# A change to a kernel

A Trainium2 kernel in raw Bass. Each change is traced through the code before it is run; then its result is given, and at the end why.

## The inputs

From the reference program:

~~~python
kernel_name = 'mk_decoder_postln_d1_seqx_r8_62f7e4'
~~~

The reference program's inputs, by name, type and shape:

~~~text
x: float32 [32, 128, 128]
ctx_1024: float32 [32, 128, 128]
mask_BxS2_ik1: int32 [32, 128]
L0_attn_ln1_g: float32 [128]
L0_attn_ln1_b: float32 [128]
L0_attn_ln2_g: float32 [128]
L0_attn_ln2_b: float32 [128]
L0_attn_ln3_g: float32 [128]
L0_attn_ln3_b: float32 [128]
L0_attn_w_pot: float32 [128, 2]
L0_attn_b_pot: float32 [2]
L0_attn_w_bk: float32 [2, 128]
L0_attn_b_bk: float32 [128]
L0_attn_w_qkv: float32 [128, 1536]
L0_attn_b_qkv: float32 [1536]
L0_attn_w_out: float32 [512, 128]
L0_attn_b_out: float32 [128]
L0_attn_w_ff1: float32 [128, 512]
L0_attn_b_ff1: float32 [512]
L0_attn_w_ff2: float32 [512, 128]
L0_attn_b_ff2: float32 [128]
L0_xattn_Wq: float32 [128, 128]
L0_xattn_bq: float32 [128]
L0_xattn_Wk: float32 [128, 128]
L0_xattn_bk: float32 [128]
L0_xattn_Wv: float32 [128, 128]
L0_xattn_bv: float32 [128]
L0_xattn_Wo: float32 [128, 128]
L0_xattn_bo: float32 [128]
L0_ffn_Wr: float32 [8, 128]
L0_ffn_W1: float32 [8, 512, 128]
L0_ffn_b1: float32 [8, 512]
L0_ffn_W2: float32 [8, 128, 512]
L0_ffn_b2: float32 [8, 128]
~~~

## The kernel

This version passes the check below. Parts that the changes do not touch are left out, as marked.

~~~python
from contextlib import ExitStack
import numpy as np
import concourse.bass as bass
from concourse import mybir
F32 = mybir.dt.float32
BF16 = mybir.dt.bfloat16
I32 = mybir.dt.int32
ALU = mybir.AluOpType
ACT = mybir.ActivationFunctionType
AX = mybir.AxisListType
P = 128
SEQS = 32
T = 4
G = SEQS // T
GT = T * P
HEADS, HD = 8, 64
PAIRS = HEADS // 2
XH, XD = 16, 8
XC = XH // 4
FF = 512
FC = FF // P
EXP = 8
ETA, DT, GAMMA_FLOOR, EPS = 0.1, 0.01, 0.1, 1e-5
XSCALE = XD ** -0.5
MASKED = -100.0
CL = 8
CN = P // CL
FAR = 1.0e5
JOBS = (
# ... lines 30 to 46 left out
NB = 8
BANK = {name: n % NB for n, name in enumerate(JOBS)}
NTH = {name: n // NB for n, name in enumerate(JOBS)}
PER_GROUP = [sum(1 for b in BANK.values() if b == n) for n in range(NB)]
def bass_decoder(nc, A):
    ctx = ExitStack()
    with ctx:
        def sb(name, shape, dt=F32):
            return ctx.enter_context(nc.sbuf_tensor(name, shape, dt))
        def sem(name):
            return ctx.enter_context(nc.semaphore(name))
        bank = [ctx.enter_context(nc.psum_tensor(f"bank{n}", [P, 512], F32)) for n in range(NB)]
# ... lines 59 to 62 left out
        after = sb("after", [P, P])
# ... lines 64 to 85 left out
        w_out = sb("w_out", [P, PAIRS, P])
        b_out_bc = sb("b_out_bc", [P, P])
        w_ff1 = sb("w_ff1", [P, FF])
        b_ff1, bg_ff1 = sb("b_ff1", [P, FC]), sb("bg_ff1", [P, FC])
        w_ff2 = sb("w_ff2", [P, FC, P])
        b_ff2_bc = sb("b_ff2_bc", [P, P])
        wq_pad, wk_pad = sb("wq_pad", [P, XC, P]), sb("wk_pad", [P, XC, P])
        bq_pad, bk_pad = sb("bq_pad", [P, XC]), sb("bk_pad", [P, XC])
        q_ones, k_ones = sb("q_ones", [P, XC]), sb("k_ones", [P, XC])
        wv_t, wo_t = sb("wv_t", [P, P]), sb("wo_t", [P, P])
        bv_col, bo_row = sb("bv_col", [P, 1]), sb("bo_row", [1, P])
        bo_bc = sb("bo_bc", [P, P])
        wr_t = sb("wr_t", [P, EXP])
        w1_t = sb("w1_t", [P, EXP, FF])
        b1_c = sb("b1_c", [P, EXP, FC])
        w2_t = sb("w2_t", [P, EXP, FC, P])
        b2_r = sb("b2_r", [EXP, P])
        minus_half = sb("minus_half", [P, SEQS])
        gamma = sb("gamma", [P, SEQS])
        green = sb("green", [P, 2, SEQS])
        vpad = sb("vpad", [P, T, XH, 32])
        negmax = [sb(f"negmax{n}", [P, 4, 32]) for n in range(2)]
# ... lines 108 to 120 left out
        Y = sb("Y", [2 * SEQS, CL + 2, 2, 2, CN])
# ... lines 122 to 124 left out
        C = sb("C", [2 * SEQS, CN, 2, 2, 4])
        Cs = sb("Cs", [2 * SEQS, CN, 16])
        cmax, crec = sb("cmax", [2 * SEQS, CN]), sb("crec", [2 * SEQS, CN])
        S = sb("S", [2 * SEQS, CN + 1, 4])
# ... lines 129 to 131 left out
        Z = sb("Z", [2 * SEQS, CL + 1, 4, CN])
# ... lines 133 to 141 left out
        den = sb("den", [P, 2, SEQS])
        ga, gb = sb("ga", [P, SEQS]), sb("gb", [P, SEQS])
        ctx.close()
        ctx = group_ctx
        xbk = sb("xbk", [P, T, P])
        x1 = sb("x1", [P, T, P])
        xf = sb("xf", [P, T, P])
        x1b = sb("x1b", [P, T, P])
        x2 = sb("x2", [P, T, P])
        xsum = sb("xsum", [P, T, P])
        xn = sb("xn", [P, T, P])
        xnT = sb("xnT", [P, GT])
        stats = sb("stats", [P, T, 6])
        mv = sb("mv", [P, T, 2])
        vare = sb("vare", [P, T])
        rstd = sb("rstd", [P, T])
        qT, kT = sb("qT", [P, PAIRS, GT]), sb("kT", [P, PAIRS, GT])
        cumg = sb("cumg", [P, T, P])
        decay = sb("decay", [P, T, P])
        mix = sb("mix", [P, 2, 4 * XC * P])
        pT = [mix[:, n, :].rearrange("p (i c n) -> p i c n", i=4, c=XC) for n in range(2)]
        v_sb = mix[:, 0, :].rearrange("p (t n) -> p t n", t=T)
        at = [mix[:, 1, n * GT * 2:(n + 1) * GT * 2].rearrange("p (r a n) -> p r a n", r=2, a=PAIRS)
              for n in range(2)]
        hebT = [sb(f"hebT{n}", [P, PAIRS, P]) for n in range(2)]
        hT = [sb(f"hT{n}", [P, FC, GT]) for n in range(2)]
        ctxT = sb("ctxT", [P, GT])
        xa, xab = sb("xa", [P, T, P]), sb("xab", [P, T, P])
        qp, kp = qT, kT
        qp_b, kp_b = sb("qp_b", [P, XC, GT], BF16), sb("kp_b", [P, XC, GT], BF16)
        qm = [sb(f"qm{n}", [P, XC, P]) for n in range(2)]
        cT = [sb(f"cT{n}", [P, XC, P]) for n in range(2)]
        rsum = sb("rsum", [P, T, XH])
        cx = sb("cx", [P, T, XH, XD])
        cxT = sb("cxT", [P, GT])
        xb = sb("xb", [P, T, P])
        top8 = sb("top8", [P, T, 8])
        lg = sb("lg", [P, T, EXP])
        keep = sb("keep", [P, T, EXP])
        lsh = sb("lsh", [P, T, EXP])
        lex = sb("lex", [P, T, EXP])
        wraw = sb("wraw", [P, T, EXP])
        wsum, wrec = sb("wsum", [P, T]), sb("wrec", [P, T])
        gate = sb("gate", [P, T, EXP])
        gateT = sb("gateT", [EXP, GT])
        acc = sb("acc", [P, T, P])
        out_sb = sb("out_sb", [P, T, P])
        full = [sem(f"bank{n}_full") for n in range(NB)]
        free = [sem(f"bank{n}_drained") for n in range(NB)]
        pre_loaded = sem("pre_loaded")
        x_loaded = [sem(f"x_loaded{q}") for q in range(4)]
        weights_loaded = sem("weights_loaded")
        ctx_loaded = sem("ctx_loaded")
        zseq_loaded = sem("zseq_loaded")
        mask_loaded, maskb_ready = sem("mask_loaded"), sem("maskb_ready")
# ... lines 197 to 214 left out
        cumg_ready = sem("cumg_ready")
        sum_ready = sem("sum_ready")
        bn_ready = sem("bn_ready")
        mv_ready = sem("mv_ready")
        vare_ready = sem("vare_ready")
        rstd_ready = sem("rstd_ready")
        xn_ready = sem("xn_ready")
        x1b_ready, xf_ready, xsum_ready, xab_ready = (
            sem("x1b_ready"), sem("xf_ready"), sem("xsum_ready"), sem("xab_ready"))
        qpb_ready, kpb_ready = sem("qpb_ready"), sem("kpb_ready")
        negmax_ready = sem("negmax_ready")
        rsum_ready = sem("rsum_ready")
        lsh_ready, lex_ready, gate_link, gate_ready = (
            sem("lsh_ready"), sem("lex_ready"), sem("gate_link"), sem("gate_ready"))
        dve_held, pool_held = sem("dve_held"), sem("pool_held")
        LN2, LN3, LNA, LNB, LNC = range(5)
        NLN = 5 * T
        def take(pe, g, name):
            b = BANK[name]
            pe.wait_ge(free[b], g * PER_GROUP[b] + NTH[name] + 1)
            return bank[b]
        def filled(eng, g, name):
            b = BANK[name]
            eng.wait_ge(full[b], g * PER_GROUP[b] + NTH[name] + 1)
            return bank[b]
        def drained(eng, g, name):
            b = BANK[name]
            eng.wait_ge(free[b], g * PER_GROUP[b] + NTH[name] + 2)
        block = ctx.enter_context(nc.Block())
        PRE_LOADS = [
# ... lines 245 to 248 left out
        LOADS = [
# ... lines 250 to 254 left out
            (w_bk_bc[:, 1, :], A["w_bk"][1:2, :].broadcast_to([P, P])),
            (b_bk_bc[:, :], A["b_bk"].broadcast_to([P, P])),
            (w_qkv[:, :], A["w_qkv"]), (b_qk[:, :], A["b_qk"]), (b_v_row[:, :], A["b_v"]),
            (w_out[:, :, :], A["w_out"]), (b_out_bc[:, :], A["b_out"].broadcast_to([P, P])),
            (w_ff1[:, :], A["w_ff1"]), (b_ff1[:, :], A["b_ff1"]), (w_ff2[:, :, :], A["w_ff2"]),
            (b_ff2_bc[:, :], A["b_ff2"].broadcast_to([P, P])),
            (wq_pad[:, :, :], A["wq_pad"]), (wk_pad[:, :, :], A["wk_pad"]),
            (bq_pad[:, :], A["bq_pad"]), (bk_pad[:, :], A["bk_pad"]),
            (q_ones[:, :], A["q_ones"]), (k_ones[:, :], A["k_ones"]),
            (wv_t[:, :], A["wv_t"]), (wo_t[:, :], A["wo_t"]), (bv_col[:, :], A["bv"]),
            (bo_row[:, :], A["bo"]), (wr_t[:, :], A["wr_t"]), (w1_t[:, :, :], A["w1_t"]),
            (b1_c[:, :, :], A["b1"]), (w2_t[:, :, :, :], A["w2_t"]), (b2_r[:, :], A["b2"]),
        ]
        @block.sync
        def _(sp):
            for dst, src in PRE_LOADS:
                sp.dma_start(dst, src).then_inc(pre_loaded, 16)
            for q in range(4):
                sp.dma_start(x_all[:, 8 * q:8 * q + 8, :],
                             A["x"][:, 8 * q:8 * q + 8, :]).then_inc(x_loaded[q], 16)
            sp.wait_ge(zrow_copied, G)
            for n in range(2):
                sp.dma_start(zpot_seq[SEQS * n:SEQS * n + SEQS, :],
                             zpot_row[n:n + 1, :].rearrange("a (s p) -> a s p", p=P)
                             ).then_inc(zseq_loaded, 16)
            sp.wait_ge(green_ready, 1)
            sp.dma_start(ctxT[:, :], A["ctxT"][:, 0:GT]).then_inc(ctx_loaded, 16)
            sp.dma_start(mask_i[:, :], A["mask"][:, 0:GT]).then_inc(mask_loaded, 16)
            with sp.Fori(0, G - 1) as g:
                filled(sp, g, "cv")
                sp.dma_start(ctxT[:, :], A["ctxT"][:, bass.ds(g * GT + GT, GT)]).then_inc(ctx_loaded, 16)
                sp.dma_start(mask_i[:, :], A["mask"][:, bass.ds(g * GT + GT, GT)]).then_inc(mask_loaded, 16)
                sp.wait_ge(xn_ready, g * NLN + NLN)
                sp.dma_start(A["out"][:, bass.ds(g * T, T), :], out_sb[:, :, :]).then_inc(out_stored, 16)
                sp.wait_ge(out_stored, g * 16 + 16)
                sp.sem_inc(out_free, 1)
            sp.wait_ge(xn_ready, G * NLN)
            sp.dma_start(A["out"][:, SEQS - T:SEQS, :], out_sb[:, :, :]).then_inc(out_stored, 16)
            sp.wait_ge(out_stored, 16 * G)
        @block.scalar
        def _(act):
            for dst, src in LOADS:
                act.dma_start(dst, src).then_inc(weights_loaded, 16)
            for n in range(G):
                act.wait_ge(zrow_mm, n + 1)
                nc.scalar.activation(zpot_row[:, n * GT:(n + 1) * GT], bank[n % 2][0:2, :],
                                     ACT.Copy).then_inc(zrow_copied, 1)
            act.wait_ge(z_ready, 1)
            nc.scalar.activation(zabs[:, :], zpot[:, 1, :], ACT.Abs).then_inc(abs_done, 1)
            act.wait_ge(abs_done, 1)
            nc.scalar.activation(zln[:, :], zabs[:, :], ACT.Exp, scale=-1.0).then_inc(exp_done, 1)
            act.wait_ge(exp_done, 1)
            nc.scalar.activation(zabs[:, :], zln[:, :], ACT.Ln, bias=1.0).then_inc(zln_ready, 1)
            act.wait_ge(bias_ready, 4)
            act.wait_ge(folded, 9)
            with act.Fori(0, G) as g:
                def drain(name, dst, func=ACT.Copy, bias=None, scale=1.0, src=None):
                    b = filled(act, g, name)
                    src_ap = b[:, :] if src is None else src(b)
                    kw = {} if bias is None else {"bias": bias}
                    nc.scalar.activation(dst, src_ap, func, scale=scale, **kw).then_inc(
                        free[BANK[name]], 1)
                drain("xh2T", xnT[:, :])
                drain("decay", decay[:, :, :].rearrange("p t n -> p (t n)"), ACT.Exp, scale=-DT)
                for p in range(PAIRS):
                    drain(f"q{p}", qT[:, p, :], ACT.Identity, bias=bg_qk[:, p:p + 1])
                for t in range(T):
                    drain(f"hpv{t}", hebT[t % 2][:, :, :].rearrange("p a n -> p (a n)"))
                drain("cv", vpad[:, :, :, 0:XD].rearrange("p t h d -> p (t h) d"),
                      src=lambda b: b[:, :].rearrange("p (n d) -> p n d", d=XD))
                drain("xh3T", xnT[:, :])
                for c in range(FC):
                    drain(f"ff1c{c}", hT[0][:, c, :], ACT.Gelu_apprx_tanh, bias=bg_ff1[:, c:c + 1])
                drain("xaT", xnT[:, :])
                for c in range(XC):
                    drain(f"qp{c}", qp[:, c, :], ACT.Identity, bias=bq_pad[:, c:c + 1])
                for t in range(T):
                    for i in range(4):
                        drain(f"st{t}i{i}", pT[t % 2][:, i, :, :].rearrange("p c n -> p (c n)"), ACT.Exp)
                    drain(f"xpv{t}", cT[t % 2][:, :, :].rearrange("p c n -> p (c n)"))
                drain("cxT", cxT[:, :])
                drain("xbT", xnT[:, :])
                act.wait_ge(lsh_ready, g + 1)
                nc.scalar.activation(lex[:, :, :], lsh[:, :, :], ACT.Exp).then_inc(lex_ready, 1)
                drain("wT", gateT[:, :], src=lambda b: b[0:EXP, :])
                for e in range(EXP):
                    for c in range(FC):
                        drain(f"h{e}c{c}", hT[e % 2][:, c, :], ACT.Gelu, bias=b1_c[:, e, c:c + 1])
        @block.gpsimd
        def _(pool):
            nc.gpsimd.memset(ones[:, :], 1.0).then_inc(pool_const, 1)
            nc.gpsimd.memset(mean_w[:, :], 1.0 / P).then_inc(pool_const, 1)
            nc.gpsimd.memset(minus_half[:, :], -0.5).then_inc(pool_const, 1)
            nc.gpsimd.memset(Y[:, 0:2, :, :, :], 0.0).then_inc(pool_const, 1)
            nc.gpsimd.memset(S[:, 0, :], 0.0).then_inc(pool_const, 1)
            nc.gpsimd.memset(vpad[:, :, :, :], 0.0).then_inc(pool_const, 1)
            for n in range(2):
                nc.gpsimd.memset(negmax[n][:, :, :], 0.0).then_inc(pool_const, 1)
            pool.wait_ge(pool_const, 8)
            nc.gpsimd.memset(Y[:, 0, 0, 0, :], 1.0).then_inc(pool_const, 1)
            nc.gpsimd.memset(Y[:, 1, 1, 0, :], 1.0).then_inc(pool_const, 1)
            nc.gpsimd.memset(S[:, 0, 2:3], 1.0).then_inc(pool_const, 1)
            nc.gpsimd.memset(vpad[:, :, :, XD:XD + 1], 1.0).then_inc(pool_const, 1)
            pool.wait_ge(mv1_ready, 1)
            nc.gpsimd.tensor_scalar(rstd1[:, :], mv1[:, :, 1], EPS, None, ALU.add).then_inc(vare1_ready, 1)
            pool.wait_ge(vare1_ready, 1)
            nc.gpsimd.tensor_tensor(rstd1[:, :], rstd1[:, :], minus_half[:, :], ALU.pow
                                    ).then_inc(rstd1_ready, 1)
            pool.wait_ge(weights_loaded, 16 * len(LOADS))
            nc.gpsimd.tensor_copy(ident_b[:, :], ident[:, :]).then_inc(folded, 1)
            nc.gpsimd.tensor_copy(future_b[:, :], future[:, :]).then_inc(folded, 1)
            nc.gpsimd.tensor_copy(pos_only_b[:, :], pos_only[:, :]).then_inc(folded, 1)
            pool.wait_ge(green_ready, 1)
            for q in range(4):
                pool.wait_ge(x_loaded[q], 16)
            with pool.Fori(0, G) as g:
                def ln_scale(stage, t):
                    n = stage * T + t
                    pool.wait_ge(mv_ready, g * NLN + n + 1)
                    pool.sem_inc(pool_held, 1)
                    nc.gpsimd.tensor_scalar(vare[:, t:t + 1], mv[:, t, 1:2], EPS, None, ALU.add
                                            ).then_inc(vare_ready, 1)
                    pool.wait_ge(vare_ready, g * NLN + n + 1)
                    nc.gpsimd.tensor_tensor(rstd[:, t:t + 1], vare[:, t:t + 1], minus_half[:, 0:1],
                                            ALU.pow).then_inc(rstd_ready, 1)
                pool.wait_ge(mask_loaded, g * 16 + 16)
                pool.sem_inc(pool_held, 1)
                nc.gpsimd.tensor_copy(mask_b[:, :], mask_i[:, :]).then_inc(maskb_ready, 1)
                nc.gpsimd.tensor_tensor(
                    xbk[:, :, :], x_all[:, bass.ds(g * T, T), :],
# ... lines 385 to 389 left out
                    ln_scale(LN2, t)
                nc.gpsimd.tensor_tensor(
                    x1b[:, :, :], x1[:, :, :],
                    b_out_bc[:, :].unsqueeze(1).broadcast_to([P, T, P]), ALU.add).then_inc(x1b_ready, 1)
                nc.gpsimd.tensor_tensor(
                    xf[:, :, :], x_all[:, bass.ds(g * T, T), :],
                    b_ff2_bc[:, :].unsqueeze(1).broadcast_to([P, T, P]), ALU.add).then_inc(xf_ready, 1)
                for t in range(T):
                    ln_scale(LN3, t)
                for c in range(XC):
                    drained(pool, g, f"kp{c}")
                    pool.sem_inc(pool_held, 1)
                    nc.gpsimd.tensor_copy(kp_b[:, c, :], kp[:, c, :]).then_inc(kpb_ready, 1)
                pool.wait_ge(xf_ready, g + 1)
                nc.gpsimd.tensor_tensor(xsum[:, :, :], xf[:, :, :], x2[:, :, :], ALU.add
                                        ).then_inc(xsum_ready, 1)
                for t in range(T):
                    ln_scale(LNA, t)
                for c in range(XC):
                    drained(pool, g, f"qp{c}")
                    pool.sem_inc(pool_held, 1)
                    nc.gpsimd.tensor_copy(qp_b[:, c, :], qp[:, c, :]).then_inc(qpb_ready, 1)
                nc.gpsimd.tensor_tensor(
                    xab[:, :, :], xa[:, :, :],
                    bo_bc[:, :].unsqueeze(1).broadcast_to([P, T, P]), ALU.add).then_inc(xab_ready, 1)
                for t in range(T):
                    ln_scale(LNB, t)
                for t in range(T):
                    ln_scale(LNC, t)
        @block.vector
        def _(dve):
# ... lines 421 to 461 left out
            def link(ins):
                links[0] += 1
                ins.then_inc(scan_link, 1)
                dve.wait_ge(scan_link, links[0])
# ... lines 466 to 513 left out
            def v3(buf):
                return buf[:, :].rearrange("p (c j) -> p c j", j=CL)
# ... lines 516 to 541 left out
            nc.vector.scalar_tensor_tensor(out=bq_pad[:, :], in0=bq_pad[:, :], scalar=XSCALE, in1=q_ones[:, :],
                                           op0=ALU.mult, op1=ALU.add).then_inc(folded, 1)
            nc.vector.tensor_tensor(bk_pad[:, :], bk_pad[:, :], k_ones[:, :], ALU.add).then_inc(folded, 1)
            nc.vector.tensor_scalar(lnb_cols[:, 1, :], ones[:, :], ln2_b[:, 0:1], None, ALU.mult
                                    ).then_inc(lnb_ready, 1)
# ... lines 547 to 556 left out
            nc.vector.tensor_copy(bo_bc[:, :], bank[4][:, 0:P]).then_inc(bias_ready, 1)
            nc.vector.tensor_scalar(w_qkv[:, :], w_qkv[:, :], ln2_g[:, 0:1], None, ALU.mult).then_inc(folded, 1)
            nc.vector.tensor_scalar(w_ff1[:, :], w_ff1[:, :], ln3_g[:, 0:1], None, ALU.mult).then_inc(folded, 1)
            dve.sem_inc(out_free, 1)
            with dve.Fori(0, G) as g:
                def ln_stats(stage, t, src):
                    n = stage * T + t
                    dve.wait_ge(sum_ready, g * NLN + n + 1)
                    nc.vector.bn_stats(stats[:, t, :], src).then_inc(bn_ready, 1)
                    dve.wait_ge(bn_ready, g * NLN + n + 1)
                    dve.sem_inc(dve_held, 1)
                    nc.vector.bn_aggr(mv[:, t, :], stats[:, t, :]).then_inc(mv_ready, 1)
                def ln_apply(stage, t, src, dst):
                    dve.wait_ge(rstd_ready, g * NLN + stage * T + t + 1)
                    nc.vector.tensor_scalar(dst, src, mv[:, t, 0:1], rstd[:, t:t + 1], ALU.subtract,
                                            ALU.mult).then_inc(xn_ready, 1)
                dve.wait_ge(xbk_ready, g + 1)
                for t in range(T):
                    nc.vector.scalar_tensor_tensor(
                        out=x1[:, t, :], in0=w_bk_bc[:, 0, :], scalar=green[:, 0, bass.ds(g * T + t, 1)],
                        in1=xbk[:, t, :], op0=ALU.mult, op1=ALU.add).then_inc(x1_part, 1)
                for t in range(T):
                    dve.wait_ge(x1_part, g * T + t + 1)
                    nc.vector.scalar_tensor_tensor(
                        out=x1[:, t, :], in0=w_bk_bc[:, 1, :], scalar=green[:, 1, bass.ds(g * T + t, 1)],
                        in1=x1[:, t, :], op0=ALU.mult, op1=ALU.add).then_inc(sum_ready, 1)
                    ln_stats(LN2, t, x1[:, t, :])
                for t in range(T):
                    ln_apply(LN2, t, x1[:, t, :], xn[:, t, :])
                for p in range(PAIRS):
                    b = filled(dve, g, f"k{p}")
                    nc.vector.tensor_scalar(kT[:, p, :], b[:, :], bg_qk[:, PAIRS + p:PAIRS + p + 1], None,
                                            ALU.add).then_inc(free[BANK[f"k{p}"]], 1)
                def values(t):
                    b = filled(dve, g, f"v{t}")
                    nc.vector.tensor_tensor(v_sb[:, t, :], b[:, :], bg_v[:, :], ALU.add
                                            ).then_inc(free[BANK[f"v{t}"]], 1)
                def decayed(t):
                    if t == 0:
                        drained(dve, g, "decay")
                    for r in range(2):
                        b = filled(dve, g, f"at{t}r{r}")
                        nc.vector.tensor_tensor(
                            at[t % 2][:, r, :, :], b[:, :].rearrange("p (a n) -> p a n", a=PAIRS),
                            decay[:, t, :].unsqueeze(1).broadcast_to([P, PAIRS, P]), ALU.mult
                        ).then_inc(free[BANK[f"at{t}r{r}"]], 1)
                def heb_sum(t):
                    if t == 0:
                        dve.wait_ge(x1b_ready, g + 1)
                    b = filled(dve, g, f"wo{t}")
                    nc.vector.tensor_tensor(x2[:, t, :], b[:, 0:P], x1b[:, t, :], ALU.add
                                            ).then_inc(free[BANK[f"wo{t}"]], 1)
                    drained(dve, g, f"wo{t}")
                    dve.sem_inc(sum_ready, 1)
                    ln_stats(LN3, t, x2[:, t, :])
# ... lines 612 to 618 left out
                heb_sum(0)
                decayed(3)
                heb_sum(1)
                ln_apply(LN3, 0, x2[:, 0, :], xn[:, 0, :])
                heb_sum(2)
                ln_apply(LN3, 1, x2[:, 1, :], xn[:, 1, :])
                heb_sum(3)
                ln_apply(LN3, 2, x2[:, 2, :], xn[:, 2, :])
                ln_apply(LN3, 3, x2[:, 3, :], xn[:, 3, :])
                for c in range(XC):
                    b = filled(dve, g, f"kp{c}")
                    nc.vector.tensor_scalar(kp[:, c, :], b[:, :], bk_pad[:, c:c + 1], None, ALU.add
                                            ).then_inc(free[BANK[f"kp{c}"]], 1)
                def residual(stage, name, t, dst, other):
                    b = filled(dve, g, name)
                    nc.vector.tensor_tensor(dst, b[:, 0:P], other, ALU.add).then_inc(free[BANK[name]], 1)
                    drained(dve, g, name)
                    dve.sem_inc(sum_ready, 1)
                    ln_stats(stage, t, dst)
                dve.wait_ge(xsum_ready, g + 1)
                for t in range(T):
                    residual(LNA, f"ff2t{t}", t, x2[:, t, :], xsum[:, t, :])
                for t in range(T):
                    ln_apply(LNA, t, x2[:, t, :], xa[:, t, :])
                def maxima(t):
                    for i in range(4):
                        b = filled(dve, g, f"mx{t}i{i}")
                        nc.vector.tensor_reduce(
                            negmax[t % 2][:, i, 16:16 + XC], b[:, :].rearrange("p (c n) -> p c n", c=XC),
                            AX.X, ALU.max, negate=True).then_inc(free[BANK[f"mx{t}i{i}"]], 1)
                    b = filled(dve, g, f"mT{t}")
                    nc.vector.tensor_tensor(
                        qm[t % 2][:, :, :], b[:, 0:P].unsqueeze(1).broadcast_to([P, XC, P]),
                        qp[:, :, t * P:(t + 1) * P], ALU.add).then_inc(free[BANK[f"mT{t}"]], 1)
                def normalise(t):
                    b = filled(dve, g, f"ctT{t}")
                    heads = b[:, :].rearrange("p (h n) -> p h n", n=32)
                    nc.vector.reciprocal(rsum[:, t, :], heads[:, :, XD]).then_inc(rsum_ready, 1)
                    dve.wait_ge(rsum_ready, g * T + t + 1)
                    nc.vector.tensor_tensor(
                        cx[:, t, :, :], heads[:, :, 0:XD],
                        rsum[:, t, :].unsqueeze(2).broadcast_to([P, XH, XD]), ALU.mult
                    ).then_inc(free[BANK[f"ctT{t}"]], 1)
                maxima(0)
                for t in range(T):
                    if t + 1 < T:
                        maxima(t + 1)
                    normalise(t)
                dve.wait_ge(xab_ready, g + 1)
                for t in range(T):
                    residual(LNB, f"xo{t}", t, x2[:, t, :], xab[:, t, :])
                for t in range(T):
                    ln_apply(LNB, t, x2[:, t, :], xb[:, t, :])
                b = filled(dve, g, "rl")
                nc.vector.tensor_copy(lg[:, :, :].rearrange("p t e -> p (t e)"), b[:, 0:T * EXP]
                                      ).then_inc(free[BANK["rl"]], 1)
                drained(dve, g, "rl")
                dve.sem_inc(dve_held, 1)
# ... lines 677 to 697 left out
                nc.vector.tensor_tensor(acc[:, :, :].rearrange("p t n -> p (t n)"), b[:, :],
                                        xb[:, :, :].rearrange("p t n -> p (t n)"), ALU.add
                                        ).then_inc(free[BANK["by"]], 1)
                drained(dve, g, "by")
                for e in range(EXP):
# ... lines 703 to 705 left out
                    for t in range(T):
                        ins = nc.vector.scalar_tensor_tensor(
                            out=acc[:, t, :], in0=b[:, t * P:(t + 1) * P], scalar=gate[:, t, e:e + 1],
                            in1=acc[:, t, :], op0=ALU.mult, op1=ALU.add)
                    ins.then_inc(free[BANK[f"y{e}"]], 1)
                drained(dve, g, f"y{EXP - 1}")
                for t in range(T):
                    dve.sem_inc(sum_ready, 1)
                    ln_stats(LNC, t, acc[:, t, :])
                dve.wait_ge(out_free, g + 1)
                for t in range(T):
                    ln_apply(LNC, t, acc[:, t, :], out_sb[:, t, :])
        @block.tensor
        def _(pe):
            mm = nc.tensor.matmul
            pe.wait_ge(pre_loaded, 16 * len(PRE_LOADS))
            pe.wait_ge(pool_const, 12)
            pe.wait_ge(wpotg_ready, 1)
            mm(bank[2][:, 0:2], mean_w[:, :], w_potg[:, :], start=True, stop=True).then_inc(wmean_mm, 1)
            pe.wait_ge(lnb_ready, 1)
            mm(bank[3][:, 0:2], lnb_cols[:, 0, :], w_pot[:, :], start=True, stop=False)
            mm(bank[3][:, 0:2], ones[0:1, :], b_pot[:, :], start=False, stop=True).then_inc(potbias_mm, 1)
# ... lines 728 to 764 left out
            with pe.Fori(0, G) as g:
                def done(ins, name):
                    ins.then_inc(full[BANK[name]], 1)
                def turn(name, stage, src):
                    for t in range(T):
                        pe.wait_ge(xn_ready, g * NLN + stage * T + t + 1)
                        if t == 0:
                            b = take(pe, g, name)
                        ins = nc.tensor.transpose(b[:, t * P:(t + 1) * P], src[:, t, :], ident[:, :])
                    done(ins, name)
                def wide(name, lhsT, rhs):
                    b = take(pe, g, name)
                    done(mm(b[:, :], lhsT, rhs, start=True, stop=True), name)
# ... lines 778 to 786 left out
                for p in range(PAIRS):
                    wide(f"q{p}", w_qkv[:, p * P:(p + 1) * P], xnT[:, :])
                    wide(f"k{p}", w_qkv[:, FF + p * P:FF + (p + 1) * P], xnT[:, :])
                def tile(t):
                    return slice(t * P, (t + 1) * P)
                def values(t):
                    wide(f"v{t}", xnT[:, tile(t)], w_qkv[:, 2 * FF:3 * FF])
                def scores(t):
                    if t == 0:
                        for p in range(PAIRS):
                            drained(pe, g, f"q{p}")
                            drained(pe, g, f"k{p}")
                    for r in range(2):
                        b = take(pe, g, f"at{t}r{r}")
                        rows = slice(HD * r, HD * r + HD)
                        for p in range(PAIRS):
                            ins = mm(b[:, tile(p)], kT[rows, p, tile(t)], qT[rows, p, tile(t)],
                                     start=True, stop=True)
                        done(ins, f"at{t}r{r}")
                def weigh(t):
                    drained(pe, g, f"v{t}")
                    b = take(pe, g, f"hpv{t}")
                    for r in range(2):
                        drained(pe, g, f"at{t}r{r}")
                        for p in range(PAIRS):
                            h = 2 * p + r
                            ins = mm(b[HD * r:HD * r + HD, tile(p)], v_sb[:, t, h * HD:(h + 1) * HD],
                                     at[t % 2][:, r, p, :], start=True, stop=True)
                    done(ins, f"hpv{t}")
                def heb_out(t):
                    drained(pe, g, f"hpv{t}")
                    b = take(pe, g, f"wo{t}")
                    for p in range(PAIRS):
                        ins = mm(b[:, 0:P], hebT[t % 2][:, p, :], w_out[:, p, :], start=(p == 0),
                                 stop=(p == PAIRS - 1))
                    done(ins, f"wo{t}")
# ... lines 823 to 858 left out
                        ins = mm(b[:, 0:P], hT[0][:, c, tile(t)], w_ff2[:, c, :], start=(c == 0),
                                 stop=(c == FC - 1))
                    done(ins, f"ff2t{t}")
                turn("xaT", LNA, xa)
                drained(pe, g, "xaT")
                for c in range(XC):
                    wide(f"qp{c}", wq_pad[:, c, :], xnT[:, :])
                def max_scores(t):
                    if t == 0:
                        pe.wait_ge(qpb_ready, g * XC + XC)
                        pe.wait_ge(kpb_ready, g * XC + XC)
                    for i in range(4):
                        b = take(pe, g, f"mx{t}i{i}")
                        rows = slice(32 * i, 32 * i + 32)
                        for c in range(XC):
                            ins = mm(b[:, tile(c)], qp_b[rows, c, tile(t)], kp_b[rows, c, tile(t)],
                                     start=True, stop=True)
                        done(ins, f"mx{t}i{i}")
                def turn_max(t):
                    for i in range(4):
                        drained(pe, g, f"mx{t}i{i}")
                    b = take(pe, g, f"mT{t}")
                    done(nc.tensor.transpose(b[:, 0:P], negmax[t % 2][:, :, :].rearrange("p i n -> p (i n)"),
                                             ident[:, :]), f"mT{t}")
                def key_scores(t):
                    drained(pe, g, f"mT{t}")
                    for i in range(4):
                        b = take(pe, g, f"st{t}i{i}")
                        rows = slice(32 * i, 32 * i + 32)
                        for c in range(XC):
                            ins = mm(b[:, tile(c)], kp[rows, c, tile(t)], qm[t % 2][rows, c, :],
                                     start=True, stop=True)
                        done(ins, f"st{t}i{i}")
                def attend(t):
                    b = take(pe, g, f"xpv{t}")
                    for i in range(4):
                        drained(pe, g, f"st{t}i{i}")
                        for c in range(XC):
                            ins = mm(b[32 * i:32 * i + 32, tile(c)], vpad[:, t, 4 * c + i, :],
                                     pT[t % 2][:, i, c, :], start=True, stop=True)
                    done(ins, f"xpv{t}")
                    drained(pe, g, f"xpv{t}")
                    b = take(pe, g, f"ctT{t}")
                    for c in range(XC):
                        ins = nc.tensor.transpose(b[:, tile(c)], cT[t % 2][:, c, :], ident[:, :])
                    done(ins, f"ctT{t}")
# ... lines 905 to 939 left out
                def expert_out(e):
                    b = take(pe, g, f"y{e}")
                    for c in range(FC):
                        drained(pe, g, f"h{e}c{c}")
                    for t in range(T):
                        for c in range(FC):
                            ins = mm(b[:, tile(t)], hT[e % 2][:, c, tile(t)], w2_t[:, e, c, :],
                                     start=(c == 0), stop=(c == FC - 1))
                    done(ins, f"y{e}")
# ... lines 949 to 952 left out
                        expert_out(e - 1)
                expert_out(EXP - 1)
def host_layout(inp):
    f = {k: np.asarray(v) for k, v in inp.items()}
    i128 = np.arange(P)
    c = np.ascontiguousarray
    def quadrants(w):
        src = w.reshape(XC, 4, XD, -1)
        dst = np.zeros((XC, 4, 32, src.shape[-1]), w.dtype)
        dst[:, :, :XD] = src
        return c(dst.reshape(XC, P, -1).transpose(2, 0, 1))
    row_one = np.zeros((4, 32, XC), np.float32)
    row_one[:, XD, :] = 1.0
    k_one = np.zeros((4, 32, XC), np.float32)
    for n in range(XC):
        k_one[:, 16 + n, n] = 1.0
    pos = np.zeros((1, 4, 32), np.float32)
    pos[:, :, XD] = MASKED
    b = f["L0_attn_b_qkv"]
    return {
        "x": c(f["x"].transpose(1, 0, 2)), "xT": c(f["x"].reshape(SEQS * P, P).T),
        "ctxT": c(f["ctx_1024"].reshape(SEQS * P, P).T), "mask": c(f["mask_BxS2_ik1"].reshape(1, -1)),
        "w_pot": f["L0_attn_w_pot"], "b_pot": f["L0_attn_b_pot"].reshape(1, 2),
        "ln1_g": f["L0_attn_ln1_g"].reshape(P, 1), "ln1_b": f["L0_attn_ln1_b"].reshape(P, 1),
        "ln2_g": f["L0_attn_ln2_g"].reshape(P, 1), "ln2_b": f["L0_attn_ln2_b"].reshape(P, 1),
        "ln3_g": f["L0_attn_ln3_g"].reshape(P, 1), "ln3_b": f["L0_attn_ln3_b"].reshape(P, 1),
        "ident": np.eye(P, dtype=np.float32), "antid": c(np.eye(P, dtype=np.float32)[::-1]),
# ... lines 980 to 983 left out
        "fold_id": c(np.tile(np.eye(SEQS, dtype=np.float32), (2, 1))),
# ... lines 985 to 987 left out
        "w_out": c(f["L0_attn_w_out"].reshape(PAIRS, P, P).transpose(1, 0, 2)),
        "b_out": f["L0_attn_b_out"].reshape(1, P),
        "w_ff1": f["L0_attn_w_ff1"], "b_ff1": c(f["L0_attn_b_ff1"].reshape(FC, P).T),
        "w_ff2": c(f["L0_attn_w_ff2"].reshape(FC, P, P).transpose(1, 0, 2)),
        "b_ff2": f["L0_attn_b_ff2"].reshape(1, P),
        "wq_pad": quadrants(f["L0_xattn_Wq"]), "wk_pad": quadrants(f["L0_xattn_Wk"]),
        "bq_pad": c(quadrants(f["L0_xattn_bq"].reshape(P, 1))[0].T),
        "bk_pad": c(quadrants(f["L0_xattn_bk"].reshape(P, 1))[0].T),
        "q_ones": row_one.reshape(P, XC), "k_ones": k_one.reshape(P, XC),
        "wv_t": c(f["L0_xattn_Wv"].T), "wo_t": c(f["L0_xattn_Wo"].T),
        "bv": f["L0_xattn_bv"].reshape(P, 1), "bo": f["L0_xattn_bo"].reshape(1, P),
        "wr_t": c(f["L0_ffn_Wr"].T),
        "w1_t": c(f["L0_ffn_W1"].transpose(2, 0, 1)),
        "b1": c(f["L0_ffn_b1"].reshape(EXP, FC, P).transpose(2, 0, 1)),
        "w2_t": c(f["L0_ffn_W2"].reshape(EXP, P, FC, P).transpose(3, 0, 2, 1)),
        "b2": f["L0_ffn_b2"],
    }
def kernel(**inputs):
    import concourse.bacc as bacc
    from concourse.bass_utils import run_bass_kernel_spmd
    arrays = {"in_" + k: np.ascontiguousarray(v) for k, v in host_layout(inputs).items()}
    nc = bacc.Bacc("TRN2", target_bir_lowering=False, num_devices=1)
    A = {k[3:]: nc.dram_tensor(k, v.shape, mybir.dt.from_np(v.dtype), kind="ExternalInput").ap()
         for k, v in arrays.items()}
    A["out"] = nc.dram_tensor("out", (P, SEQS, P), F32, kind="ExternalOutput").ap()
    bass_decoder(nc, A)
    r = run_bass_kernel_spmd(nc, [arrays], core_ids=[0])
    return np.ascontiguousarray(r.results[0]["out"].transpose(1, 0, 2))
~~~

## The check

Each version is built for the chip and then run in the instruction-level simulator with its race detector on. The run must end, and the outputs must be finite and agree with the reference within bounds. A version can fail by a data race, a semaphore race, a deadlock, NaN or inf, wrong values, a read of memory that it has not written, or a refusal by the build. The simulator fills memory that was never written with NaN and refuses most reads of bytes that still belong to an earlier tile.

## Change 1, to the kernel above

~~~diff
--- before.py
+++ after.py
@@ -4,6 +4,7 @@
 from concourse import mybir
 F32 = mybir.dt.float32
 BF16 = mybir.dt.bfloat16
+F32R = mybir.dt.float32r
 I32 = mybir.dt.int32
 ALU = mybir.AluOpType
 ACT = mybir.ActivationFunctionType
@@ -92,6 +93,7 @@
         wq_pad, wk_pad = sb("wq_pad", [P, XC, P]), sb("wk_pad", [P, XC, P])
         bq_pad, bk_pad = sb("bq_pad", [P, XC]), sb("bk_pad", [P, XC])
         q_ones, k_ones = sb("q_ones", [P, XC]), sb("k_ones", [P, XC])
+        low_rows = sb("low_rows", [P, 2])
         wv_t, wo_t = sb("wv_t", [P, P]), sb("wo_t", [P, P])
         bv_col, bo_row = sb("bv_col", [P, 1]), sb("bo_row", [1, P])
         bo_bc = sb("bo_bc", [P, P])
@@ -148,7 +150,7 @@
         xf = sb("xf", [P, T, P])
         x1b = sb("x1b", [P, T, P])
         x2 = sb("x2", [P, T, P])
-        xsum = sb("xsum", [P, T, P])
+        xsum = xf
         xn = sb("xn", [P, T, P])
         xnT = sb("xnT", [P, GT])
         stats = sb("stats", [P, T, 6])
@@ -166,10 +168,12 @@
         hebT = [sb(f"hebT{n}", [P, PAIRS, P]) for n in range(2)]
         hT = [sb(f"hT{n}", [P, FC, GT]) for n in range(2)]
         ctxT = sb("ctxT", [P, GT])
-        xa, xab = sb("xa", [P, T, P]), sb("xab", [P, T, P])
+        xa = sb("xa", [P, T, P])
+        xab = xbk
         qp, kp = qT, kT
-        qp_b, kp_b = sb("qp_b", [P, XC, GT], BF16), sb("kp_b", [P, XC, GT], BF16)
-        qm = [sb(f"qm{n}", [P, XC, P]) for n in range(2)]
+        high = [sb(f"high{n}", [P, GT], F32R) for n in range(2)]
+        qr, kr = sb("qr", [P, XC, GT], F32R), sb("kr", [P, XC, GT], F32R)
+        qm = [sb(f"qm{n}", [P, XC, P], F32R) for n in range(2)]
         cT = [sb(f"cT{n}", [P, XC, P]) for n in range(2)]
         rsum = sb("rsum", [P, T, XH])
         cx = sb("cx", [P, T, XH, XD])
@@ -184,7 +188,7 @@
         wsum, wrec = sb("wsum", [P, T]), sb("wrec", [P, T])
         gate = sb("gate", [P, T, EXP])
         gateT = sb("gateT", [EXP, GT])
-        acc = sb("acc", [P, T, P])
+        acc = x1
         out_sb = sb("out_sb", [P, T, P])
         full = [sem(f"bank{n}_full") for n in range(NB)]
         free = [sem(f"bank{n}_drained") for n in range(NB)]
@@ -221,7 +225,8 @@
         xn_ready = sem("xn_ready")
         x1b_ready, xf_ready, xsum_ready, xab_ready = (
             sem("x1b_ready"), sem("xf_ready"), sem("xsum_ready"), sem("xab_ready"))
-        qpb_ready, kpb_ready = sem("qpb_ready"), sem("kpb_ready")
+        qhigh_ready, khigh_ready = sem("qhigh_ready"), sem("khigh_ready")
+        qr_ready, kr_ready = sem("qr_ready"), sem("kr_ready")
         negmax_ready = sem("negmax_ready")
         rsum_ready = sem("rsum_ready")
         lsh_ready, lex_ready, gate_link, gate_ready = (
@@ -261,6 +266,7 @@
             (wq_pad[:, :, :], A["wq_pad"]), (wk_pad[:, :, :], A["wk_pad"]),
             (bq_pad[:, :], A["bq_pad"]), (bk_pad[:, :], A["bk_pad"]),
             (q_ones[:, :], A["q_ones"]), (k_ones[:, :], A["k_ones"]),
+            (low_rows[:, :], A["low_rows"]),
             (wv_t[:, :], A["wv_t"]), (wo_t[:, :], A["wo_t"]), (bv_col[:, :], A["bv"]),
             (bo_row[:, :], A["bo"]), (wr_t[:, :], A["wr_t"]), (w1_t[:, :, :], A["w1_t"]),
             (b1_c[:, :, :], A["b1"]), (w2_t[:, :, :, :], A["w2_t"]), (b2_r[:, :], A["b2"]),
@@ -320,6 +326,18 @@
                     drain(f"q{p}", qT[:, p, :], ACT.Identity, bias=bg_qk[:, p:p + 1])
                 for t in range(T):
                     drain(f"hpv{t}", hebT[t % 2][:, :, :].rearrange("p a n -> p (a n)"))
+                def split(name, which, c, full, bias, high_ready, split_ready):
+                    b = filled(act, g, name)
+                    if c >= 2:
+                        act.wait_ge(split_ready, g * XC + c - 1)
+                    elif name[0] == "q":
+                        act.wait_ge(kr_ready, g * XC + c + 3)
+                    nc.scalar.activation(high[c % 2][:, :], b[:, :], ACT.Identity, bias=bias
+                                         ).then_inc(high_ready, 1)
+                    nc.scalar.activation(full, b[:, :], ACT.Identity, bias=bias
+                                         ).then_inc(free[BANK[name]], 1)
+                for c in range(XC):
+                    split(f"kp{c}", 1, c, kp[:, c, :], bk_pad[:, c:c + 1], khigh_ready, kr_ready)
                 drain("cv", vpad[:, :, :, 0:XD].rearrange("p t h d -> p (t h) d"),
                       src=lambda b: b[:, :].rearrange("p (n d) -> p n d", d=XD))
                 drain("xh3T", xnT[:, :])
@@ -327,7 +345,7 @@
                     drain(f"ff1c{c}", hT[0][:, c, :], ACT.Gelu_apprx_tanh, bias=bg_ff1[:, c:c + 1])
                 drain("xaT", xnT[:, :])
                 for c in range(XC):
-                    drain(f"qp{c}", qp[:, c, :], ACT.Identity, bias=bq_pad[:, c:c + 1])
+                    split(f"qp{c}", 0, c, qp[:, c, :], bq_pad[:, c:c + 1], qhigh_ready, qr_ready)
                 for t in range(T):
                     for i in range(4):
                         drain(f"st{t}i{i}", pT[t % 2][:, i, :, :].rearrange("p c n -> p (c n)"), ACT.Exp)
@@ -396,19 +414,11 @@
                     b_ff2_bc[:, :].unsqueeze(1).broadcast_to([P, T, P]), ALU.add).then_inc(xf_ready, 1)
                 for t in range(T):
                     ln_scale(LN3, t)
-                for c in range(XC):
-                    drained(pool, g, f"kp{c}")
-                    pool.sem_inc(pool_held, 1)
-                    nc.gpsimd.tensor_copy(kp_b[:, c, :], kp[:, c, :]).then_inc(kpb_ready, 1)
                 pool.wait_ge(xf_ready, g + 1)
                 nc.gpsimd.tensor_tensor(xsum[:, :, :], xf[:, :, :], x2[:, :, :], ALU.add
                                         ).then_inc(xsum_ready, 1)
                 for t in range(T):
                     ln_scale(LNA, t)
-                for c in range(XC):
-                    drained(pool, g, f"qp{c}")
-                    pool.sem_inc(pool_held, 1)
-                    nc.gpsimd.tensor_copy(qp_b[:, c, :], qp[:, c, :]).then_inc(qpb_ready, 1)
                 nc.gpsimd.tensor_tensor(
                     xab[:, :, :], xa[:, :, :],
                     bo_bc[:, :].unsqueeze(1).broadcast_to([P, T, P]), ALU.add).then_inc(xab_ready, 1)
@@ -625,10 +635,15 @@
                 heb_sum(3)
                 ln_apply(LN3, 2, x2[:, 2, :], xn[:, 2, :])
                 ln_apply(LN3, 3, x2[:, 3, :], xn[:, 3, :])
+                def split(name, which, c, full, out, high_ready, split_ready):
+                    dve.wait_ge(high_ready, g * XC + c + 1)
+                    drained(dve, g, name)
+                    nc.vector.scalar_tensor_tensor(
+                        out=out, in0=high[c % 2][:, :].bitcast(F32),
+                        scalar=low_rows[:, which:which + 1], in1=full, op0=ALU.mult, op1=ALU.add
+                    ).then_inc(split_ready, 1)
                 for c in range(XC):
-                    b = filled(dve, g, f"kp{c}")
-                    nc.vector.tensor_scalar(kp[:, c, :], b[:, :], bk_pad[:, c:c + 1], None, ALU.add
-                                            ).then_inc(free[BANK[f"kp{c}"]], 1)
+                    split(f"kp{c}", 1, c, kp[:, c, :], kr[:, c, :], khigh_ready, kr_ready)
                 def residual(stage, name, t, dst, other):
                     b = filled(dve, g, name)
                     nc.vector.tensor_tensor(dst, b[:, 0:P], other, ALU.add).then_inc(free[BANK[name]], 1)
@@ -644,12 +659,12 @@
                     for i in range(4):
                         b = filled(dve, g, f"mx{t}i{i}")
                         nc.vector.tensor_reduce(
-                            negmax[t % 2][:, i, 16:16 + XC], b[:, :].rearrange("p (c n) -> p c n", c=XC),
+                            negmax[t % 2][:, i, 28:28 + XC], b[:, :].rearrange("p (c n) -> p c n", c=XC),
                             AX.X, ALU.max, negate=True).then_inc(free[BANK[f"mx{t}i{i}"]], 1)
                     b = filled(dve, g, f"mT{t}")
                     nc.vector.tensor_tensor(
                         qm[t % 2][:, :, :], b[:, 0:P].unsqueeze(1).broadcast_to([P, XC, P]),
-                        qp[:, :, t * P:(t + 1) * P], ALU.add).then_inc(free[BANK[f"mT{t}"]], 1)
+                        qr[:, :, t * P:(t + 1) * P].bitcast(F32), ALU.add).then_inc(free[BANK[f"mT{t}"]], 1)
                 def normalise(t):
                     b = filled(dve, g, f"ctT{t}")
                     heads = b[:, :].rearrange("p (h n) -> p h n", n=32)
@@ -659,6 +674,8 @@
                         cx[:, t, :, :], heads[:, :, 0:XD],
                         rsum[:, t, :].unsqueeze(2).broadcast_to([P, XH, XD]), ALU.mult
                     ).then_inc(free[BANK[f"ctT{t}"]], 1)
+                for c in range(XC):
+                    split(f"qp{c}", 0, c, qp[:, c, :], qr[:, c, :], qhigh_ready, qr_ready)
                 maxima(0)
                 for t in range(T):
                     if t + 1 < T:
@@ -865,13 +882,13 @@
                     wide(f"qp{c}", wq_pad[:, c, :], xnT[:, :])
                 def max_scores(t):
                     if t == 0:
-                        pe.wait_ge(qpb_ready, g * XC + XC)
-                        pe.wait_ge(kpb_ready, g * XC + XC)
+                        pe.wait_ge(qr_ready, g * XC + XC)
+                        pe.wait_ge(kr_ready, g * XC + XC)
                     for i in range(4):
                         b = take(pe, g, f"mx{t}i{i}")
                         rows = slice(32 * i, 32 * i + 32)
                         for c in range(XC):
-                            ins = mm(b[:, tile(c)], qp_b[rows, c, tile(t)], kp_b[rows, c, tile(t)],
+                            ins = mm(b[:, tile(c)], qr[rows, c, tile(t)], kr[rows, c, tile(t)],
                                      start=True, stop=True)
                         done(ins, f"mx{t}i{i}")
                 def turn_max(t):
@@ -886,7 +903,7 @@
                         b = take(pe, g, f"st{t}i{i}")
                         rows = slice(32 * i, 32 * i + 32)
                         for c in range(XC):
-                            ins = mm(b[:, tile(c)], kp[rows, c, tile(t)], qm[t % 2][rows, c, :],
+                            ins = mm(b[:, tile(c)], kr[rows, c, tile(t)], qm[t % 2][rows, c, :],
                                      start=True, stop=True)
                         done(ins, f"st{t}i{i}")
                 def attend(t):
@@ -959,15 +976,19 @@
     def quadrants(w):
         src = w.reshape(XC, 4, XD, -1)
         dst = np.zeros((XC, 4, 32, src.shape[-1]), w.dtype)
-        dst[:, :, :XD] = src
+        for n in range(3):
+            dst[:, :, n * XD:(n + 1) * XD] = src
         return c(dst.reshape(XC, P, -1).transpose(2, 0, 1))
     row_one = np.zeros((4, 32, XC), np.float32)
-    row_one[:, XD, :] = 1.0
+    row_one[:, 24, :] = 1.0
     k_one = np.zeros((4, 32, XC), np.float32)
     for n in range(XC):
-        k_one[:, 16 + n, n] = 1.0
+        k_one[:, 28 + n, n] = 1.0
     pos = np.zeros((1, 4, 32), np.float32)
-    pos[:, :, XD] = MASKED
+    pos[:, :, 24] = MASKED
+    low = np.zeros((4, 32, 2), np.float32)
+    low[:, 16:24, 0] = -1.0
+    low[:, 8:16, 1] = -1.0
     b = f["L0_attn_b_qkv"]
     return {
         "x": c(f["x"].transpose(1, 0, 2)), "xT": c(f["x"].reshape(SEQS * P, P).T),
@@ -994,6 +1015,7 @@
         "bq_pad": c(quadrants(f["L0_xattn_bq"].reshape(P, 1))[0].T),
         "bk_pad": c(quadrants(f["L0_xattn_bk"].reshape(P, 1))[0].T),
         "q_ones": row_one.reshape(P, XC), "k_ones": k_one.reshape(P, XC),
+        "low_rows": low.reshape(P, 2),
         "wv_t": c(f["L0_xattn_Wv"].T), "wo_t": c(f["L0_xattn_Wo"].T),
         "bv": f["L0_xattn_bv"].reshape(P, 1), "bo": f["L0_xattn_bo"].reshape(1, P),
         "wr_t": c(f["L0_ffn_Wr"].T),
~~~

### Trace

1. The diff, hunk by hunk:
 - Adds the `F32R` name and `low_rows` [P,2], with a load and a host array.
 - `xsum = xf`, `xab = xbk`, `acc = x1` become aliases.
 - `qp_b`/`kp_b` go; `high[2]`, `qr`, `kr` come; `qm` turns F32R.
 - `qpb_ready`/`kpb_ready` become `qhigh_ready`, `khigh_ready`, `qr_ready`, `kr_ready`.
 - ACT gains `split` for kp (after hpv, before cv) and qp.
 - GpSimd loses both copy loops with their `drained` waits.
 - DVE gains `split` for kp and qp, and `negmax` columns move from 16 to 28.
 - PE reads `qr`, `kr`. The host packs three copies per quadrant, with ones at rows 24 and 28+n.

2. Space. Removed per partition: `xsum`, `xab`, `acc` at 2048 B each, and the two bf16 tiles at 4096 B each, 14336 B in all. Added: `high` 4096 B, `qr` and `kr` 16384 B, `low_rows` 8 B. Growth is about 6 KiB. Declarations are left out, so no total can be formed.

3. Does `xsum = xf` clash? GpSimd writes `xf`, waits `xf_ready >= g+1`, then adds `x2` in place. `ln_scale(LN3, 3)` has already waited for `mv_ready` at g*20+8, and that count follows the four heb_sum writes of `x2`. DVE reads `xsum` after `xsum_ready`. The next write of `xf` comes a group later on GpSimd, behind `ln_scale(LNA, 3)`. That wait needs the last LNA statistics, which follow the last residual read through `sum_ready`. The alias holds.

4. Does `acc = x1` clash? The readers of `x1` are DVE's second `scalar_tensor_tensor` into it, DVE statistics and applies for LN2, and GpSimd's `x1b`. DVE's wait for `x1b_ready` in `heb_sum(0)` precedes the `by` write of `acc`. In the next group, `x1` is rewritten only after `xbk_ready`. GpSimd gives that after its LNC scales, and DVE's own LNC applies precede the rewrite in its queue. For that same-engine edge, the last `ln_apply(LNC, 3)` reads `acc[:, 3]`, while the first new write is to slice 0. Reads come ahead of writes in a strict FIFO.

5. The `high` slots, by numbers at g=0:
 - kp c=0 and 1 take slots 0 and 1 with no wait. c=2 waits `kr_ready >= 1` and c=3 waits >= 2, which are the DVE readers of slots 0 and 1.
 - qp c=0 waits `kr_ready >= 3` (reader of kp c=2) and c=1 waits >= 4. c=2 and c=3 wait `qr_ready >= 1` and 2.
 - A middle group, g=3, gives 12+1 for kp c=2, the same pattern.
 - kp c=0 of the next group follows ACT's `st` drains. Those need key scores built on `qm`, which DVE forms after all four qp splits.
 The slots are covered. DVE waits both `high_ready` and `drained`, so both ACT outputs are complete.

6. Do the new kp writes hit `kT` still in use? `kp = kT`. ACT reaches kp after draining `hpv3`, whose matmul consumes `at3`, made from `scores(3)`. PE matmuls complete in program order, so the `kT` reads are over. `qp = qT` comes later still. The next group's `kT` write by DVE follows that engine's splits, whose outputs PE waited for.

7. The arithmetic of the split. With q rows (high, full, full-high) in bands 0-7, 8-15 and 16-23, `low_rows` column 0 is -1 at 16:24, and column 1 is -1 at 8:16. Products per band are q·k, q·(k-high k) and (q-high q)·k. Once the outputs round to F32R, the first band is high·high, so the sum approximates q·k. Row 24 has q one and `pos` mask, and rows 28+n have k one and the negated maximum. The columns 28:32 fit the 32-wide `negmax`, and the memset zeros the rest. `vpad` keeps its own one at `XD`, and `normalise` reads `XD`, so those agree.

8. Operand rules. Both operands of the new products are F32R, and the output goes to fp32 PSUM. DVE reads `high` and `qr` through a F32 bitcast of equal width, at 4-byte alignment. `split` has both tensor inputs starting at partition 0, so the quadrant hang does not arise. `low_rows` arrives by a load counted by `16 * len(LOADS)`, awaited by GpSimd before `folded`. DVE's own prologue wait is in left-out lines. ACT's position for kp before cv depends on PE lines 823-858, also left out, so an order conflict there cannot be judged.

9. Next, the removed GpSimd loops and the waits they carried. Before the kp copies stood `drained(pool, g, f"kp{c}")`; the following `xsum` add had its own cover, as step 3 shows. Before the `xab` add stood `drained(pool, g, f"qp{c}")`. A qp bank is filled only after `turn("xaT", LNA, xa)`, where PE waits `xn_ready` for all four LNA applies. That wait therefore placed the `xab` add after every write of `xa`.

10. What orders the `xab` add now? The GpSimd sequence is: `ln_scale(LNA, t)` for t=0..3, then at once `tensor_tensor(xab, xa, bo_bc)`. At g=0, t=3, the last wait is `mv_ready >= 2*4+3+1 = 12`, then `vare_ready >= 12`, then the pow that increments `rstd_ready` to 12. DVE writes `xa` only in `ln_apply(LNA, t, x2, xa)`, and for t=3 that begins with `wait_ge(rstd_ready, 12)`. So the write of `xa[:, 3, :]` can start only once the pow has finished, while the `xab` add sits directly behind that pow with no wait. There is no GpSimd wait on `xn_ready` between them, and no lines are left out there. The pair conflicts on `xa[:, 3, :]` and on the earlier slices too: `mv_ready` 12 precedes even `ln_apply(LNA, 0)` in DVE's queue.

11. Could another wait close it? DVE's `xab_ready` wait orders only the residual reads. The engines are separate instruction streams joined only by semaphores, per the Trainium skill's architecture overview. The edge is open in every group. In group 0 the read may see NaN; later groups would add the previous group's `xa`.

12. `xab = xbk` itself is sound: DVE consumed `xbk` before LN2 statistics, and the LNB residual reads precede the next group's `xbk` write through `mv_ready`.

13. Weighing. The missing order between GpSimd's read of `xa` and DVE's write is certain on every schedule. Wrong values or NaN would be its results, so they rank behind it, and so does a space refusal, which the printed lines do not establish. The forecast is a data race on `xa`, met in the first group.

Verdict before the run: it fails with a data race (chance of passing: 4 in 100).

### Result

The version failed with a data race.

~~~text
RaceCondition: Single-core race (core 0)
READ(xa) without proper synchronization with prior op WRITE(xa) which is DVE instruction #261, but this READ is only synchronized with DVE instructions through #260.
Prior Instruction I-1240 : DVE TensorScalarPtr wait:S[rstd_ready]>=R[DVE_tmp_1199] out=[dt.float32@xa_set:[[512, 128], [1, 128]]] in=[dt.float32@x2_set:[[512, 128], [1, 128]], dt.float32@mv_set:[[8, 128], [1, 1]], dt.float32@rstd_set:[[4, 128], [1, 1]]] op0=AluOpType.subtract reverse0=False op1=AluOpType.mult reverse1=False apply_transpose=False is_tensor_scalar_addr=False is_scalar_tensor_tensor=False is_tensor_tensor_scan=False negate_second_output=False  update:S[xn_ready]++1
Current Instruction I-578 :  PL TensorTensor out=[dt.float32@xbk_set:[[512, 128], [1, 512]]] in=[dt.float32@xa_set:[[512, 128], [1, 512]], dt.float32@bo_bc_set:[[128, 128], [0, 4], [1, 128]]] op=AluOpType.add  update:S[xab_ready]++1
~~~

## Trying a fix

Step 10 found this fault. Writer I-1240, DVE #261, is an LNA `ln_apply` writing `xa`. Reader I-578 is GpSimd's `xab` add, covered only through #260. The removed `drained` waits on `qp{c}` had carried this order; a wait on `xn_ready` must replace them.

~~~diff
--- before.py
+++ after.py
@@ -420,4 +420,5 @@
                 for t in range(T):
                     ln_scale(LNA, t)
+                pool.wait_ge(xn_ready, g * NLN + LNA * T + T)
                 nc.gpsimd.tensor_tensor(
                     xab[:, :, :], xa[:, :, :],
~~~

At g=0 the wait asks for 12, which the fourth LNA apply supplies, so all of `xa` is written. The four scales those applies need stand ahead of the wait, so no cycle forms. LNB increments come only after later GpSimd scales, so the count is safe. Remaining risks are a hidden order conflict around the early ACT `kp` drains and the F32R precision; both look smaller than the cured fault. Chance of passing: 87 in 100.

The patched version failed with a data race.

~~~text
RaceCondition: Single-core race (core 0)
WRITE(x1) without proper synchronization with prior op READ(x1) which is DVE instruction #365, but this WRITE is only synchronized with DVE instructions through #364.
Prior Instruction I-1531 : DVE TensorScalarPtr wait:S[rstd_ready]>=R[DVE_tmp_1498] out=[dt.float32@out_sb_set:[[512, 128], [1, 128]]] in=[dt.float32@x1_set:[[512, 128], [1, 128]], dt.float32@mv_set:[[8, 128], [1, 1]], dt.float32@rstd_set:[[4, 128], [1, 1]]] op0=AluOpType.subtract reverse0=False op1=AluOpType.mult reverse1=False apply_transpose=False is_tensor_scalar_addr=False is_scalar_tensor_tensor=False is_tensor_tensor_scan=False negate_second_output=False  update:S[xn_ready]++1
[cut]
~~~

### A second try, on top of the first

The run shows the first fault gone: `xa` is no longer named, and the race that it hid now appears. I-1531, DVE #365, is an LNC `ln_apply` reading `acc`, now `x1`, into `out_sb`. The WRITE(x1) is covered only through #364; its line is cut, but it is likely the next group's first `x1` write on DVE. `acc = x1` set this off. GpSimd's LNC scales waited for `mv_ready`, so the following `xbk_ready` proves the last `bn_aggr` complete, not the four applies behind it. Step 4 relied on queue order, which the check does not accept. Each group must wait for `xn_ready` at `g * NLN` before writing `x1`. One wait ahead of the loop covers all four slices and keeps the alias. `xsum` and `xab` are ordered through `mv_ready`.

~~~diff
--- before.py
+++ after.py
@@ -583,4 +583,5 @@
                                             ALU.mult).then_inc(xn_ready, 1)
                 dve.wait_ge(xbk_ready, g + 1)
+                dve.wait_ge(xn_ready, g * NLN)
                 for t in range(T):
                     nc.vector.scalar_tensor_tensor(
~~~

At g=1 the wait asks for 20, reached when the last LNC apply of group 0 completes; at g=0 it asks for 0. Those applies stand earlier in the same queue and do not depend on later DVE work, so no deadlock arises. Later writes of `x1` follow this wait. What remains is a further race at the group boundary, or F32R accuracy, which no run has yet measured. Chance of passing: 87 in 100.

The patched version passed the check.

The pass confirms both waits together under the check; the patched version was not run on a chip. They cure both unordered pairs and keep every alias. "Each group must wait for `xn_ready` at `g * NLN`" is too strong: a wait per slice for that slice's LNC apply would serve. A wait for `(g + 1) * NLN` at the end of DVE's group body would also do. The cut write was guessed; in the printed lines only DVE writes `x1` or `acc`, and the pass with a wait directly ahead of the next group's first `x1` write bears the guess out. The runs do not show that a chip needs this second wait: both instructions are in DVE's one in-order queue, so it may do no more than satisfy the check.

## Why change 1 failed

The deciding rule comes from the code and the first message: a read on another engine needs a wait that cannot be met before its writer completes, directly or through a chain of waits. Before the change, `turn("xaT", LNA, xa)` on PE and the `qp` drains supplied it for `xa`.

The second run adds the rule for one engine: under this check, a DVE instruction that writes what an earlier DVE instruction reads also needs a wait that cannot be met before the read completes, or an explicit drain, and place in the queue is not enough. Before the change `acc` was a tile of its own, so the LNC applies did not read the bytes that the next group's `x1` writes replace.

A chip could be harmed by the first fault: the Trainium skill's architecture overview says that engines run in parallel and meet only through semaphores, so the add can read stale `xa`. This was not run on a chip.

The trace in hindsight. The forecast was right. Steps 9 and 10 decided it: the first found the order that the removed wait carried, the second recounted 2*4+3+1 = 12 and found no wait behind it.

Step 7 is false in "q rows (high, full, full-high)": column 0 of `low_rows` is 0 in both first bands, so both hold q rounded to F32R, and only 16:24 holds the remainder.

Step 4 is wrong to close the same-engine edge of `acc = x1` with "Reads come ahead of writes in a strict FIFO". The run with only the `xa` repair failed on an LNC apply's read of `x1` followed by a write of it, so queue order alone was not enough for this check. The step also compared only the read of slice 3 with the first write to slice 0, and passed over the LNC apply that reads slice 0 itself.

Step 8 leaned on left-out lines for the kp and cv order and DVE's load wait, and step 2 could form no space total. The patched version keeps all of these, so its pass bears them out under this check.

To carry over. When a copy loop and its waits are removed from an engine, list what each wait also ordered for the next instruction there, here the `xab` add reading `xa`. Check that a remaining wait covers the last writer and not only the step before it. When two tiles become one, as in `acc = x1`, make the same check for the last reader, even on the same engine and across the loop's edge.
